# A change to a kernel

A Trainium2 kernel in raw Bass. Each change is traced through the code before it is run; then its result is given, and at the end why.

## The inputs

From the reference program:

~~~python
kernel_name = 'mk_xattn_seq_d1_seqx_r4_fa4a87'
_drawn_inputs = setup_inputs
def setup_inputs(seed: int=0):
    np.random.seed(seed)
    _w = jnp.asarray
    def _rec_inputs():
        import jax
        import jax.numpy as jnp
        _rk = jax.random.key(seed)
        x = -0.000125 + 0.9999 * jax.random.normal(jax.random.fold_in(_rk, 1), (16, 128, 1024), jnp.float32)
        _lenS = 128 - jax.random.randint(jax.random.fold_in(_rk, 7), (16,), 0, max(1, 128 // 4) + 1, jnp.int32)
        _lenS2 = 128 - jax.random.randint(jax.random.fold_in(_rk, 8), (16,), 0, max(1, 128 // 4) + 1, jnp.int32)
        _ctx_4096P = jax.random.normal(jax.random.fold_in(_rk, 11), (16, 16, 1024), jnp.float32)
        _ctx_4096c = jax.random.dirichlet(jax.random.fold_in(_rk, 511), 0.3 * jnp.ones((16,), jnp.float32), (16, 128))
        _ctx_4096t = jnp.einsum('bsk,bkd->bsd', _ctx_4096c, _ctx_4096P)
        _ctx_4096t = _ctx_4096t * jax.lax.rsqrt(jnp.mean(jnp.square(_ctx_4096t)) + 1e-12) * 0.953939
        ctx_4096 = -1.52775e-05 + 0.999936 * (_ctx_4096t + 0.3 * jax.random.normal(jax.random.fold_in(_rk, 611), (16, 128, 1024), jnp.float32))
        return (x, ctx_4096)
    x, ctx_4096 = _rec_inputs()
    def _L0_xattn_setup():
        import jax, jax.numpy as jnp
        import numpy as np
        B, C, N, H = (16, 128, 1024, 8)
        key = jax.random.key(seed)
        ks = jax.random.split(key, 10)
        s = 0.02
        return {'rgb_emb': jax.random.normal(ks[0], (B, C, N), jnp.float32), 'geo_emb': jax.random.normal(ks[1], (B, C, N), jnp.float32), 'wq_rgb': jax.random.normal(ks[2], (C, C), jnp.float32) * s, 'wk_rgb': jax.random.normal(ks[3], (C, C), jnp.float32) * s, 'wv_rgb': jax.random.normal(ks[4], (C, C), jnp.float32) * s, 'wq_point': jax.random.normal(ks[5], (C, C), jnp.float32) * s, 'wk_point': jax.random.normal(ks[6], (C, C), jnp.float32) * s, 'wv_point': jax.random.normal(ks[7], (C, C), jnp.float32) * s, 'proj_r2p': jax.random.normal(ks[8], (C, C), jnp.float32) * s, 'proj_p2r': jax.random.normal(ks[9], (C, C), jnp.float32) * s}
    _L0_xattn_all = _L0_xattn_setup()
    _L0_xattn_in = {k: v for k, v in _L0_xattn_all.items() if k in ('wq_rgb', 'wk_rgb', 'wv_rgb', 'wq_point', 'wk_point', 'wv_point', 'proj_r2p', 'proj_p2r')}
    del _L0_xattn_all
    return {'x': x, 'ctx_4096': ctx_4096, 'L0_xattn_wq_rgb': _L0_xattn_in['wq_rgb'], 'L0_xattn_wk_rgb': _L0_xattn_in['wk_rgb'], 'L0_xattn_wv_rgb': _L0_xattn_in['wv_rgb'], 'L0_xattn_wq_point': _L0_xattn_in['wq_point'], 'L0_xattn_wk_point': _L0_xattn_in['wk_point'], 'L0_xattn_wv_point': _L0_xattn_in['wv_point'], 'L0_xattn_proj_r2p': _L0_xattn_in['proj_r2p'], 'L0_xattn_proj_p2r': _L0_xattn_in['proj_p2r']}
def setup_inputs(seed=0):
    import zlib
    import numpy as np
    out = dict(_drawn_inputs(seed))
    spreads = {}
    factors = {'L0_xattn_wq_rgb': 8.0,
     'L0_xattn_wk_rgb': 8.0,
     'L0_xattn_wv_rgb': 5.733,
     'L0_xattn_wq_point': 8.0,
     'L0_xattn_wk_point': 8.0,
     'L0_xattn_wv_point': 6.041,
     'L0_xattn_proj_r2p': 5.559,
     'L0_xattn_proj_p2r': 5.836}
    for name, (base, spread) in spreads.items():
        noise = np.random.default_rng([zlib.crc32(name.encode()), seed]).standard_normal(out[name].shape)
        drawn = base * np.exp(spread * noise) if base else spread * noise
        out[name] = jnp.asarray(drawn.astype(out[name].dtype))
    for name, factor in factors.items():
        out[name] = (out[name] * factor).astype(out[name].dtype)
    return out
~~~

## The kernel

This version passes the check below.

~~~python
from contextlib import ExitStack
import concourse.bass as bass
from concourse import mybir
F32 = mybir.dt.float32
F32R = mybir.dt.float32r
ALU = mybir.AluOpType
ACT = mybir.ActivationFunctionType
P = 128
HEADS = 8
TILE = 128
BANK = 512
QUAD = 32
RAW_SLOTS = 6
SPLIT_SLOTS = 3
OUT_SLOTS = 5
PAIRS = 2
OFF_HEAD = -3.0e38
WARM = 42
WQR, WKR, WKP, WQP, PP, PR, WVP, WVR = range(8)
VECTOR_PAIRS = ((5, 6), (8, 9), (11, 12), (14, 15))
def bass_cross_channel_attention(nc: bass.Bass, x, ctx, weights, out):
    B, C, N = x.shape
    D = C // HEADS
    SCALE = float(D) ** -0.5
    HALF = N // 2
    TILES = N // TILE
    QUADS = P // QUAD
    on_vector = [b for pair in VECTOR_PAIRS for b in pair]
    on_tensor = [b for b in range(B) if b not in on_vector]
    assert C == P and HALF == BANK and B == 16 and on_tensor[0] == 0
    with ExitStack() as stack:
        def sb(name, shape, dt=F32):
            return stack.enter_context(nc.sbuf_tensor(name, shape, dt))
        def psum(name, shape):
            return stack.enter_context(nc.psum_tensor(name, shape, F32))
        def sem(name):
            return stack.enter_context(nc.semaphore(name))
        xz = sb("xz", [P, PAIRS, 2, N])
        gz = sb("gz", [P, PAIRS, 2, N])
        xt = sb("xt", [P, 2, N])
        gt = sb("gt", [P, 2, N])
        x_raw = sb("x_raw", [P, RAW_SLOTS, N])
        g_raw = sb("g_raw", [P, RAW_SLOTS, N])
        x_hi = sb("x_hi", [P, SPLIT_SLOTS, N], F32R)
        x_lo = sb("x_lo", [P, SPLIT_SLOTS, N], F32R)
        g_hi = sb("g_hi", [P, SPLIT_SLOTS, N], F32R)
        g_lo = sb("g_lo", [P, SPLIT_SLOTS, N], F32R)
        out_sb = sb("out_sb", [P, OUT_SLOTS, N])
        gram_hi = sb("gram_hi", [P, P], F32R)
        gram_lo = sb("gram_lo", [P, P], F32R)
        uv = sb("uv", [P, 2, P])
        scores = sb("scores", [P, 2, P])
        min_neg = sb("min_neg", [P, 2])
        expd = sb("expd", [P, 2, P])
        row_sum = sb("row_sum", [P, 2])
        row_inv = sb("row_inv", [P, 2])
        probs = sb("probs", [P, 2, P])
        y_sb = sb("y_sb", [P, 2, P])
        t_hi = sb("t_hi", [P, 2, 2, P], F32R)
        t_lo = sb("t_lo", [P, 2, 2, P], F32R)
        w_sb = sb("w_sb", [P, 8, P])
        wu_hi = sb("wu_hi", [P, 2, P], F32R)
        wu_lo = sb("wu_lo", [P, 2, P], F32R)
        warm = sb("warm", [P, P], mybir.dt.bfloat16)
        ident2 = sb("ident2", [P, 2, P])
        head_mask = sb("head_mask", [P, P])
        out_ps = psum("out_ps", [P, N])
        xt_ps = psum("xt_ps", [P, BANK])
        gt_ps = psum("gt_ps", [P, BANK])
        gram_bank = psum("gram_bank", [P, BANK])
        uv_bank = psum("uv_bank", [P, BANK])
        sy_bank = psum("sy_bank", [P, BANK])
        t_bank = psum("t_bank", [P, BANK])
        gram_ps = gram_bank[:, 0:P]
        uv_ps = uv_bank[:, 0:2 * P]
        s_ps = sy_bank[:, 0:2 * P]
        y_ps = sy_bank[:, 2 * P:4 * P]
        t_ps = t_bank[:, 0:2 * P]
        x_first = sem("x_first")
        g_first = sem("g_first")
        xz_loaded = [sem(f"xz_loaded{s}") for s in range(PAIRS)]
        gz_loaded = [sem(f"gz_loaded{s}") for s in range(PAIRS)]
        x_loaded = [sem(f"x_loaded{s}") for s in range(RAW_SLOTS)]
        g_loaded = [sem(f"g_loaded{s}") for s in range(RAW_SLOTS)]
        out_stored = [sem(f"out_stored{s}") for s in range(OUT_SLOTS)]
        last_stored = [sem(f"last_stored{half}") for half in range(2)]
        w_loaded = sem("w_loaded")
        wu_loaded = sem("wu_loaded")
        warm_ready = sem("warm_ready")
        wu_hi_ready = sem("wu_hi_ready")
        wu_lo_ready = sem("wu_lo_ready")
        ident_ready = sem("ident_ready")
        mask_ready = sem("mask_ready")
        xt_done = sem("xt_done")
        gt_done = sem("gt_done")
        xt_copied = sem("xt_copied")
        xt_turned = sem("xt_turned")
        gt_ready = sem("gt_ready")
        gram_done = sem("gram_done")
        gram_hi_ready = sem("gram_hi_ready")
        gram_lo_ready = sem("gram_lo_ready")
        uv_done = sem("uv_done")
        uv_copied = sem("uv_copied")
        s_done = sem("s_done")
        s_masked = sem("s_masked")
        exp_done = sem("exp_done")
        inv_done = sem("inv_done")
        probs_ready = sem("probs_ready")
        y_done = sem("y_done")
        y_copied = sem("y_copied")
        t_done = sem("t_done")
        t_summed = sem("t_summed")
        t_hi_ready = sem("t_hi_ready")
        t_lo_ready = sem("t_lo_ready")
        x_hi_ready = sem("x_hi_ready")
        g_hi_ready = sem("g_hi_ready")
        x_lo_ready = sem("x_lo_ready")
        g_lo_ready = sem("g_lo_ready")
        half_done = sem("half_done")
        half_copied = sem("half_copied")
        x_turn = x.rearrange("b (a k) (q m) -> q k (b a) m", a=QUADS, q=QUADS)
        g_turn = ctx.rearrange("b (a k) (q m) -> q k (b a) m", a=QUADS, q=QUADS)
        def load_turned(eng, src, dst, loaded, pair, quads):
            first = VECTOR_PAIRS[pair][0]
            for q in quads:
                into = dst[q * QUAD:(q + 1) * QUAD, pair % PAIRS, :, :]
                eng.dma_start(into.rearrange("p e (a m) -> p (e a) m", a=QUADS),
                              src[q][:, QUADS * first:QUADS * (first + 2), :]).then_inc(loaded[pair % PAIRS], 16)
        def pair_turned(eng, pair):
            eng.wait_ge(xt_turned, 4 * pair + 4)
            eng.wait_ge(gt_ready, 2 * VECTOR_PAIRS[pair][1] + 2)
        def x_turned_half(eng, b, half):
            if b in on_vector:
                eng.wait_ge(xt_turned, 2 * on_vector.index(b) + 1 + half)
            else:
                eng.wait_ge(xt_copied, 2 * on_tensor.index(b) + 1 + half)
        issued_in = {2 + 2 * pair if pair < PAIRS else VECTOR_PAIRS[pair - PAIRS][1] + 1: pair
                     for pair in range(len(VECTOR_PAIRS))}
        first, second = slice(0, HALF), slice(HALF, N)
        def plain_loaded(eng, b, loaded):
            eng.wait_ge(loaded[b % RAW_SLOTS], 16 * (b // RAW_SLOTS) + 16)
        block = stack.enter_context(nc.Block())
        @block.gpsimd
        def _(pool):
            nc.gpsimd.memset(ident2[:, :, :], 0.0).then_inc(ident_ready, 1)
            pool.wait_ge(ident_ready, 1)
            nc.gpsimd.affine_select(out=ident2[:, :, :], in_=ident2[:, :, :], compare_op=ALU.not_equal, fill=1.0,
                                    base=0, pattern=[[0, 2], [-1, P]], channel_multiplier=1).then_inc(ident_ready, 1)
            nc.gpsimd.memset(head_mask[:, :], 0.0).then_inc(mask_ready, 1)
            pool.wait_ge(mask_ready, 1)
            mask = head_mask[:, :].rearrange("p (h d) -> p h d", h=HEADS)
            nc.gpsimd.affine_select(out=mask, in_=mask, compare_op=ALU.is_ge, fill=OFF_HEAD, base=0,
                                    pattern=[[-D, HEADS], [0, D]], channel_multiplier=1).then_inc(mask_ready, 1)
            pool.wait_ge(mask_ready, 2)
            nc.gpsimd.affine_select(out=mask, in_=mask, compare_op=ALU.is_ge, fill=OFF_HEAD, base=D - 1,
                                    pattern=[[D, HEADS], [0, D]], channel_multiplier=-1).then_inc(mask_ready, 1)
            for b in range(B):
                raw_slot, slot = b % RAW_SLOTS, b % SPLIT_SLOTS
                if b >= SPLIT_SLOTS:
                    pool.wait_ge(half_done, 2 * (b - SPLIT_SLOTS) + 2)
                pool.wait_ge(x_hi_ready, b + 1)
                nc.gpsimd.tensor_tensor(x_lo[:, slot, :], x_raw[:, raw_slot, :], x_hi[:, slot, :].bitcast(F32),
                                        ALU.subtract).then_inc(x_lo_ready, 1)
                pool.wait_ge(g_hi_ready, b + 1)
                nc.gpsimd.tensor_tensor(g_lo[:, slot, :], g_raw[:, raw_slot, :], g_hi[:, slot, :].bitcast(F32),
                                        ALU.subtract).then_inc(g_lo_ready, 1)
        @block.sync
        def _(sp):
            def load_plain(b):
                slot = b % RAW_SLOTS
                sp.dma_start(x_raw[:, slot, :], x[b]).then_inc(x_loaded[slot], 16)
                sp.dma_start(g_raw[:, slot, :], ctx[b]).then_inc(g_loaded[slot], 16)
            def store(b):
                sp.wait_ge(half_copied, 2 * b + 2)
                sp.dma_start(out[b], out_sb[:, b % OUT_SLOTS, :]).then_inc(out_stored[b % OUT_SLOTS], 16)
            sp.dma_start(x_raw[:, 0, first], x[0][:, first]).then_inc(x_first, 16)
            sp.dma_start(x_raw[:, 0, second], x[0][:, second]).then_inc(x_loaded[0], 16)
            load_plain(1)
            sp.dma_start(w_sb[:, WQR:WKR + 1, :], weights[:, WQR:WKR + 1, :]).then_inc(wu_loaded, 16)
            load_plain(2)
            sp.dma_start(w_sb[:, WKP:, :], weights[:, WKP:, :]).then_inc(w_loaded, 16)
            load_plain(3)
            load_plain(4)
            for i in range(2, B + 4):
                for b in range(5, B):
                    if i == max(2, b - 1 if b in on_vector else b - 3):
                        if b >= RAW_SLOTS:
                            sp.wait_ge(x_lo_ready, b - RAW_SLOTS + 1)
                            sp.wait_ge(g_lo_ready, b - RAW_SLOTS + 1)
                        load_plain(b)
                x_pair, g_pair = issued_in.get(i), issued_in.get(i - 1)
                if x_pair is not None:
                    if x_pair >= PAIRS:
                        pair_turned(sp, x_pair - PAIRS)
                    load_turned(sp, x_turn, xz, xz_loaded, x_pair, (0, 1))
                if g_pair is not None:
                    load_turned(sp, g_turn, gz, gz_loaded, g_pair, (0, 1))
                if i >= 5:
                    store(i - 5)
            for half in range(2):
                sp.wait_ge(half_copied, 2 * B - 1 + half)
                cols = slice(half * HALF, (half + 1) * HALF)
                sp.dma_start(out[B - 1][:, cols], out_sb[:, (B - 1) % OUT_SLOTS, cols]).then_inc(last_stored[half], 16)
            for s in range(OUT_SLOTS):
                sp.wait_ge(out_stored[s], 16 * len(range(s, B - 1, OUT_SLOTS)))
            for half in range(2):
                sp.wait_ge(last_stored[half], 16)
        @block.tensor
        def _(pe):
            def turn(b, half, raw, first_loaded, loaded, ps, done):
                if b == 0 and half == 0:
                    pe.wait_ge(first_loaded, 16)
                else:
                    plain_loaded(pe, b, loaded)
                for t in range(TILES // 2):
                    cols = slice(half * HALF + t * TILE, half * HALF + (t + 1) * TILE)
                    last = nc.tensor.transpose(ps[:, t * TILE:(t + 1) * TILE], raw[:, b % RAW_SLOTS, cols],
                                               ident2[:, 0, :])
                last.then_inc(done, 1)
            def turn_half(b, half):
                n = on_tensor.index(b)
                if n or half:
                    pe.wait_ge(xt_copied, 2 * n + half)
                turn(b, half, x_raw, x_first, x_loaded, xt_ps, xt_done)
                if n or half:
                    pe.wait_ge(gt_ready, 2 * b + 1 if half else 2 * on_tensor[n - 1] + 2)
                turn(b, half, g_raw, g_first, g_loaded, gt_ps, gt_done)
            def gram_half(b, half):
                x_turned_half(pe, b, half)
                pe.wait_ge(gt_ready, 2 * b + 1 + half)
                if half == 0 and b >= 1:
                    pe.wait_ge(gram_lo_ready, b)
                for t in range(half * TILES // 2, (half + 1) * TILES // 2):
                    cols = slice(t * TILE, (t + 1) * TILE)
                    last = nc.tensor.matmul(gram_ps, xt[:, b % 2, cols], gt[:, b % 2, cols], start=(t == 0),
                                            stop=(t == TILES - 1))
                if half == 1:
                    last.then_inc(gram_done, 1)
            def last_parts(b, half, first=0, end=6):
                slot = b % SPLIT_SLOTS
                cols = slice(half * HALF, (half + 1) * HALF)
                parts = [(t_hi, 0, x_hi), (t_hi, 1, g_hi), (t_hi, 0, x_lo), (t_hi, 1, g_lo), (t_lo, 0, x_hi), (t_lo, 1, g_hi)]
                if half == 0:
                    pe.wait_ge(t_hi_ready, b + 1)
                if first == 0 and b >= 1:
                    pe.wait_ge(half_copied, 2 * (b - 1) + 1 + half)
                for n in range(first, end):
                    w, which, moving = parts[n]
                    if half == 0 and n == 2:
                        pe.wait_ge(x_lo_ready, b + 1)
                        pe.wait_ge(g_lo_ready, b + 1)
                    if half == 0 and n == 4:
                        pe.wait_ge(t_lo_ready, b + 1)
                    last = nc.tensor.matmul(out_ps[:, cols], w[:, b % 2, which, :], moving[:, slot, cols], start=(n == 0),
                                            stop=(n == len(parts) - 1))
                if end == len(parts):
                    last.then_inc(half_done, 1)
            def uv_product(s):
                pe.wait_ge(gram_lo_ready, s + 1)
                if s == 0:
                    pe.wait_ge(wu_lo_ready, 1)
                else:
                    pe.wait_ge(uv_copied, s)
                nc.tensor.matmul(uv_ps, gram_hi[:, :], wu_hi[:, :, :], start=True, stop=False)
                nc.tensor.matmul(uv_ps, gram_hi[:, :], wu_lo[:, :, :], start=False, stop=False)
                nc.tensor.matmul(uv_ps, gram_lo[:, :], wu_hi[:, :, :], start=False, stop=True).then_inc(uv_done, 1)
            def y_product(y):
                if y >= 1:
                    pe.wait_ge(y_copied, y)
                pe.wait_ge(probs_ready, y + 1)
                for a, wv in enumerate((WVP, WVR)):
                    last = nc.tensor.matmul(y_ps[:, a * P:(a + 1) * P], probs[:, a, :], w_sb[:, wv, :],
                                            start=True, stop=True)
                last.then_inc(y_done, 1)
            pe.wait_ge(warm_ready, 1)
            for _ in range(WARM):
                nc.tensor.matmul(out_ps[:, 0:P], warm[:, :], warm[:, :], start=True, stop=True)
            pe.wait_ge(ident_ready, 2)
            for i in range(B + 4):
                g, s, y, l = i - 1, i - 2, i - 3, i - 4
                if l >= 0:
                    if l != B - 2:
                        last_parts(l, 0)
                    if l < B - 3 or l == B - 1:
                        last_parts(l, 1)
                if 0 <= s < B and l >= 0:
                    uv_product(s)
                if i in on_tensor:
                    turn_half(i, 0)
                if 0 <= s < B and l < 0:
                    uv_product(s)
                if 0 <= y < B and i not in on_tensor:
                    y_product(y)
                if i == B + 2:
                    last_parts(B - 2, 1, 0, 3)
                if 0 <= g < B:
                    gram_half(g, 0)
                if 0 <= y < B and i in on_tensor:
                    y_product(y)
                if i in on_tensor:
                    turn_half(i, 1)
                if 0 <= y < B:
                    pe.wait_ge(y_copied, y + 1)
                    if y >= 1:
                        pe.wait_ge(t_lo_ready, y)
                    nc.tensor.matmul(t_ps[:, 0:P], y_sb[:, 1, :], w_sb[:, PR, :], start=True, stop=True)
                    nc.tensor.matmul(t_ps[:, P:2 * P], y_sb[:, 0, :], w_sb[:, PP, :], start=True,
                                     stop=True).then_inc(t_done, 1)
                if i == B + 2:
                    last_parts(B - 2, 1, 3, 6)
                if 0 <= g < B:
                    gram_half(g, 1)
                if 0 <= s < B:
                    pe.wait_ge(uv_copied, s + 1)
                    if s == 0:
                        pe.wait_ge(w_loaded, 16)
                    else:
                        pe.wait_ge(s_masked, 2 * s)
                    nc.tensor.matmul(s_ps[:, 0:P], uv[:, 0, :], w_sb[:, WKP, :], start=True, stop=True)
                    nc.tensor.matmul(s_ps[:, P:2 * P], w_sb[:, WQP, :], uv[:, 1, :], start=True,
                                     stop=True).then_inc(s_done, 1)
                if i == B + 1:
                    last_parts(B - 3, 1)
                    last_parts(B - 2, 0)
        @block.scalar
        def _(act):
            def split_hi(b, raw, loaded, hi, hi_ready):
                plain_loaded(act, b, loaded)
                if b == 0:
                    act.wait_ge(x_first, 16)
                    act.wait_ge(g_first, 16)
                if b >= SPLIT_SLOTS:
                    act.wait_ge(half_done, 2 * (b - SPLIT_SLOTS) + 2)
                nc.scalar.copy(hi[:, b % SPLIT_SLOTS, :], raw[:, b % RAW_SLOTS, :]).then_inc(hi_ready, 1)
            def evacuate(b, half):
                act.wait_ge(half_done, 2 * b + 1 + half)
                if half == 0 and b >= OUT_SLOTS:
                    act.wait_ge(out_stored[b % OUT_SLOTS], 16 * (b // OUT_SLOTS))
                cols = slice(half * HALF, (half + 1) * HALF)
                nc.scalar.copy(out_sb[:, b % OUT_SLOTS, cols], out_ps[:, cols]).then_inc(half_copied, 1)
            def copy_xt(b, half):
                act.wait_ge(xt_done, 2 * on_tensor.index(b) + 1 + half)
                if b >= 2:
                    act.wait_ge(gram_done, b - 1)
                nc.scalar.copy(xt[:, b % 2, half * HALF:(half + 1) * HALF], xt_ps[:, :]).then_inc(xt_copied, 1)
            nc.scalar.dma_start(g_raw[:, 0, first], ctx[0][:, first]).then_inc(g_first, 16)
            nc.scalar.dma_start(g_raw[:, 0, second], ctx[0][:, second]).then_inc(g_loaded[0], 16)
            for i in range(B + 4):
                s, y, l = i - 2, i - 3, i - 4
                x_pair, g_pair = issued_in.get(i), issued_in.get(i - 1)
                if 0 <= s < B:
                    act.wait_ge(gram_done, s + 1)
                    if s >= 1:
                        act.wait_ge(uv_done, s)
                    nc.scalar.copy(gram_hi[:, :], gram_ps).then_inc(gram_hi_ready, 1)
                if 0 <= y < B:
                    if y >= 1:
                        act.wait_ge(probs_ready, y)
                    for a in range(2):
                        act.wait_ge(s_masked, 2 * y + 1 + a)
                        nc.scalar.activation(expd[:, a, :], scores[:, a, :], ACT.Exp,
                                             bias=min_neg[:, a:a + 1], scale=-1.0,
                                             accum_out=row_sum[:, a:a + 1]).then_inc(exp_done, 1)
                if 0 <= s < B:
                    split_hi(s, x_raw, x_loaded, x_hi, x_hi_ready)
                if x_pair is not None:
                    if x_pair >= PAIRS:
                        pair_turned(act, x_pair - PAIRS)
                    load_turned(act, x_turn, xz, xz_loaded, x_pair, (2,))
                if g_pair is not None:
                    load_turned(act, g_turn, gz, gz_loaded, g_pair, (2,))
                if l >= 0:
                    evacuate(l, 0)
                if l >= 0 and l not in (B - 3, B - 2):
                    evacuate(l, 1)
                if 0 <= s < B:
                    act.wait_ge(uv_done, s + 1)
                    if s >= 1:
                        act.wait_ge(s_done, s)
                    nc.scalar.copy(uv[:, :, :], uv_ps.rearrange("p (a c) -> p a c", a=2)).then_inc(uv_copied, 1)
                if i in on_tensor:
                    copy_xt(i, 0)
                if 0 <= s < B:
                    split_hi(s, g_raw, g_loaded, g_hi, g_hi_ready)
                if x_pair is not None:
                    load_turned(act, x_turn, xz, xz_loaded, x_pair, (3,))
                if g_pair is not None:
                    load_turned(act, g_turn, gz, gz_loaded, g_pair, (3,))
                if i in on_tensor:
                    copy_xt(i, 1)
                if 0 <= y < B:
                    act.wait_ge(t_summed, y + 1)
                    if y >= 2:
                        act.wait_ge(half_done, 2 * y - 2)
                    nc.scalar.copy(t_hi[:, y % 2, :, :], t_ps.rearrange("p (a c) -> p a c", a=2)).then_inc(t_hi_ready, 1)
                if l in (B - 3, B - 2):
                    evacuate(l, 1)
                if i == 1:
                    act.wait_ge(wu_loaded, 16)
                    nc.scalar.copy(wu_hi[:, :, :], w_sb[:, WQR:WKR + 1, :]).then_inc(wu_hi_ready, 1)
        @block.vector
        def _(dve):
            def turn_half(b, half, src, loaded, dst, turned):
                n = on_vector.index(b)
                pair, at = n // 2, n % 2
                dve.wait_ge(loaded[pair % PAIRS], 64 * (pair // PAIRS) + 64)
                dve.wait_ge(gram_done, b - 1)
                blocks = src[:, pair % PAIRS, at, :].rearrange("p (a j i) -> p j a i", a=QUADS, i=QUAD)
                first = half * TILES // 2
                cols = slice(half * HALF, (half + 1) * HALF)
                nc.vector.transpose(dst[:, b % 2, cols].rearrange("p (j a k) -> p j a k", a=QUADS, k=QUAD),
                                    blocks[:, first:first + TILES // 2, :, :]).then_inc(turned, 1)
            def copy_gt(b, half):
                dve.wait_ge(gt_done, 2 * on_tensor.index(b) + 1 + half)
                if b >= 2:
                    dve.wait_ge(gram_done, b - 1)
                nc.vector.tensor_copy(gt[:, b % 2, half * HALF:(half + 1) * HALF], gt_ps[:, :]).then_inc(gt_ready, 1)
            nc.vector.memset(warm[:, :], 0.0).then_inc(warm_ready, 1)
            dve.wait_ge(ident_ready, 2)
            dve.wait_ge(mask_ready, 3)
            t_both = t_ps.rearrange("p (a c) -> p a c", a=2)
            for i in range(B + 3):
                g, y = i - 2, i - 3
                small_on = 0 <= y < B
                if small_on:
                    dve.wait_ge(s_done, y + 1)
                    for a in range(2):
                        nc.vector.tensor_tensor_reduce(out=scores[:, a, :], in0=s_ps[:, a * P:(a + 1) * P],
                                                       in1=head_mask[:, :], scale=-SCALE, scalar=3.0e38, op0=ALU.add,
                                                       op1=ALU.min, accum_out=min_neg[:, a:a + 1]).then_inc(s_masked, 1)
                if i == 2:
                    dve.wait_ge(wu_hi_ready, 1)
                    nc.vector.tensor_tensor(wu_lo[:, :, :], w_sb[:, WQR:WKR + 1, :], wu_hi[:, :, :].bitcast(F32),
                                            ALU.subtract).then_inc(wu_lo_ready, 1)
                if 0 <= g < B:
                    dve.wait_ge(gram_hi_ready, g + 1)
                    if g >= 1:
                        dve.wait_ge(uv_done, g)
                    nc.vector.tensor_tensor(gram_lo[:, :], gram_ps, gram_hi[:, :].bitcast(F32),
                                            ALU.subtract).then_inc(gram_lo_ready, 1)
                if i in on_vector:
                    turn_half(i, 0, xz, xz_loaded, xt, xt_turned)
                if small_on:
                    dve.wait_ge(exp_done, 2 * y + 2)
                    nc.vector.reciprocal(row_inv[:, :], row_sum[:, :]).then_inc(inv_done, 1)
                    dve.wait_ge(inv_done, y + 1)
                    if y >= 1:
                        dve.wait_ge(y_done, y)
                    nc.vector.tensor_tensor(probs[:, :, :], expd[:, :, :],
                                            row_inv[:, :].unsqueeze(2).to_broadcast([P, 2, P]),
                                            ALU.mult).then_inc(probs_ready, 1)
                if i in on_vector:
                    turn_half(i, 0, gz, gz_loaded, gt, gt_ready)
                    turn_half(i, 1, xz, xz_loaded, xt, xt_turned)
                if i in on_tensor:
                    copy_gt(i, 0)
                if small_on:
                    dve.wait_ge(y_done, y + 1)
                    if y >= 1:
                        dve.wait_ge(t_done, y)
                    nc.vector.tensor_copy(y_sb[:, :, :], y_ps.rearrange("p (a c) -> p a c", a=2)).then_inc(y_copied, 1)
                if i in on_vector:
                    turn_half(i, 1, gz, gz_loaded, gt, gt_ready)
                if small_on:
                    dve.wait_ge(t_done, y + 1)
                    nc.vector.tensor_tensor(t_both, t_both, ident2[:, :, :], ALU.add).then_inc(t_summed, 1)
                if i in on_tensor:
                    copy_gt(i, 1)
                if small_on:
                    dve.wait_ge(t_hi_ready, y + 1)
                    if y >= 2:
                        dve.wait_ge(half_done, 2 * y - 2)
                    nc.vector.tensor_tensor(t_lo[:, y % 2, :, :], t_both, t_hi[:, y % 2, :, :].bitcast(F32),
                                            ALU.subtract).then_inc(t_lo_ready, 1)
def kernel(**inputs):
    import numpy as _np
    import concourse.bacc as _bacc
    from concourse import mybir as _mybir
    from concourse.bass_utils import run_bass_kernel_spmd as _run
    w = {name[len("L0_xattn_"):]: _np.asarray(a) for name, a in inputs.items() if name.startswith("L0_xattn_")}
    packed = [w["wq_rgb"].T, w["wk_rgb"].T, w["wk_point"].T, w["wq_point"].T, w["proj_p2r"].T, w["proj_r2p"].T,
              w["wv_point"], w["wv_rgb"]]
    arrays = {
        "in_x_dram": _np.ascontiguousarray(inputs["x"]),
        "in_ctx_dram": _np.ascontiguousarray(inputs["ctx_4096"]),
        "in_weights_dram": _np.ascontiguousarray(_np.stack(packed, axis=1)),
    }
    nc = _bacc.Bacc("TRN2", target_bir_lowering=False, num_devices=1)
    args = [nc.dram_tensor(name, a.shape, _mybir.dt.from_np(a.dtype), kind="ExternalInput").ap()
            for name, a in arrays.items()]
    out = nc.dram_tensor("out_0_dram", arrays["in_x_dram"].shape, _mybir.dt.float32, kind="ExternalOutput").ap()
    bass_cross_channel_attention(nc, *args, out)
    r = _run(nc, [arrays], core_ids=[0])
    return r.results[0]["out_0_dram"]
~~~

## The check

Each version is built for the chip and then run in the instruction-level simulator with its race detector on. The run must end, and the outputs must be finite and agree with the reference within bounds. A version can fail by a data race, a semaphore race, a deadlock, NaN or inf, wrong values, a read of memory that it has not written, or a refusal by the build. The simulator fills memory that was never written with NaN and refuses most reads of bytes that still belong to an earlier tile. The race detector takes semaphore waits and drains, with what follows from them, as order. Queue order serves between TensorE's matmuls and transposes, except in the row-tile case below; on another engine it does not order a compute instruction's write after an earlier compute instruction's read, whatever the distance. It also counts as data races, when nothing orders them, two engines on one PSUM bank and 32-partition quadrant, reads included; two matmuls from different row tiles of one tiling mode into one bank and quadrant; and two Pool instructions in which different Q7 cores both read or both write the same 16 partitions, the cores being counted from each operand's start partition. A wait on an engine's compute instruction covers its earlier compute instructions. Most reads of SBUF or PSUM bytes last written under another tensor's name are refused, padding included.

## Change 1, to the kernel above

~~~diff
--- before.py
+++ after.py
@@ -15,7 +15,7 @@
 OUT_SLOTS = 5
 PAIRS = 2
 OFF_HEAD = -3.0e38
-WARM = 42
+WARM = 36
 WQR, WKR, WKP, WQP, PP, PR, WVP, WVR = range(8)
 VECTOR_PAIRS = ((5, 6), (8, 9), (11, 12), (14, 15))
 def bass_cross_channel_attention(nc: bass.Bass, x, ctx, weights, out):
@@ -74,6 +74,7 @@
         gram_ps = gram_bank[:, 0:P]
         uv_ps = uv_bank[:, 0:2 * P]
         s_ps = sy_bank[:, 0:2 * P]
+        last_s_ps = xt_ps[:, 0:2 * P]
         y_ps = sy_bank[:, 2 * P:4 * P]
         t_ps = t_bank[:, 0:2 * P]
         x_first = sem("x_first")
@@ -83,7 +84,7 @@
         x_loaded = [sem(f"x_loaded{s}") for s in range(RAW_SLOTS)]
         g_loaded = [sem(f"g_loaded{s}") for s in range(RAW_SLOTS)]
         out_stored = [sem(f"out_stored{s}") for s in range(OUT_SLOTS)]
-        last_stored = [sem(f"last_stored{half}") for half in range(2)]
+        last_stored = [sem(f"last_stored{part}") for part in range(3)]
         w_loaded = sem("w_loaded")
         wu_loaded = sem("wu_loaded")
         warm_ready = sem("warm_ready")
@@ -118,6 +119,8 @@
         g_lo_ready = sem("g_lo_ready")
         half_done = sem("half_done")
         half_copied = sem("half_copied")
+        quarter_done = sem("quarter_done")
+        quarter_copied = sem("quarter_copied")
         x_turn = x.rearrange("b (a k) (q m) -> q k (b a) m", a=QUADS, q=QUADS)
         g_turn = ctx.rearrange("b (a k) (q m) -> q k (b a) m", a=QUADS, q=QUADS)
         def load_turned(eng, src, dst, loaded, pair, quads):
@@ -137,6 +140,7 @@
         issued_in = {2 + 2 * pair if pair < PAIRS else VECTOR_PAIRS[pair - PAIRS][1] + 1: pair
                      for pair in range(len(VECTOR_PAIRS))}
         first, second = slice(0, HALF), slice(HALF, N)
+        third, fourth = slice(HALF, HALF + HALF // 2), slice(HALF + HALF // 2, N)
         def plain_loaded(eng, b, loaded):
             eng.wait_ge(loaded[b % RAW_SLOTS], 16 * (b // RAW_SLOTS) + 16)
         block = stack.enter_context(nc.Block())
@@ -197,14 +201,17 @@
                     load_turned(sp, g_turn, gz, gz_loaded, g_pair, (0, 1))
                 if i >= 5:
                     store(i - 5)
-            for half in range(2):
-                sp.wait_ge(half_copied, 2 * B - 1 + half)
-                cols = slice(half * HALF, (half + 1) * HALF)
-                sp.dma_start(out[B - 1][:, cols], out_sb[:, (B - 1) % OUT_SLOTS, cols]).then_inc(last_stored[half], 16)
+            last_slot = (B - 1) % OUT_SLOTS
+            sp.wait_ge(half_copied, 2 * B - 1)
+            sp.dma_start(out[B - 1][:, first], out_sb[:, last_slot, first]).then_inc(last_stored[0], 16)
+            sp.wait_ge(quarter_copied, 1)
+            sp.dma_start(out[B - 1][:, third], out_sb[:, last_slot, third]).then_inc(last_stored[1], 16)
+            sp.wait_ge(quarter_copied, 2)
+            sp.dma_start(out[B - 1][:, fourth], out_sb[:, last_slot, fourth]).then_inc(last_stored[2], 16)
             for s in range(OUT_SLOTS):
                 sp.wait_ge(out_stored[s], 16 * len(range(s, B - 1, OUT_SLOTS)))
-            for half in range(2):
-                sp.wait_ge(last_stored[half], 16)
+            for part in range(3):
+                sp.wait_ge(last_stored[part], 16)
         @block.tensor
         def _(pe):
             def turn(b, half, raw, first_loaded, loaded, ps, done):
@@ -236,15 +243,15 @@
                                             stop=(t == TILES - 1))
                 if half == 1:
                     last.then_inc(gram_done, 1)
-            def last_parts(b, half, first=0, end=6):
+            def last_product(b, half, start=0, end=6):
                 slot = b % SPLIT_SLOTS
                 cols = slice(half * HALF, (half + 1) * HALF)
                 parts = [(t_hi, 0, x_hi), (t_hi, 1, g_hi), (t_hi, 0, x_lo), (t_hi, 1, g_lo), (t_lo, 0, x_hi), (t_lo, 1, g_hi)]
-                if half == 0:
+                if half == 0 and start == 0:
                     pe.wait_ge(t_hi_ready, b + 1)
-                if first == 0 and b >= 1:
+                if start == 0 and b >= 1:
                     pe.wait_ge(half_copied, 2 * (b - 1) + 1 + half)
-                for n in range(first, end):
+                for n in range(start, end):
                     w, which, moving = parts[n]
                     if half == 0 and n == 2:
                         pe.wait_ge(x_lo_ready, b + 1)
@@ -255,6 +262,15 @@
                                             stop=(n == len(parts) - 1))
                 if end == len(parts):
                     last.then_inc(half_done, 1)
+            def last_quarter(cols):
+                b = B - 1
+                slot = b % SPLIT_SLOTS
+                parts = [(t_hi, 0, x_hi), (t_hi, 1, g_hi), (t_hi, 0, x_lo), (t_hi, 1, g_lo), (t_lo, 0, x_hi), (t_lo, 1, g_hi)]
+                pe.wait_ge(half_copied, 2 * b)
+                for n, (w, which, moving) in enumerate(parts):
+                    last = nc.tensor.matmul(out_ps[:, cols], w[:, b % 2, which, :], moving[:, slot, cols], start=(n == 0),
+                                            stop=(n == len(parts) - 1))
+                last.then_inc(quarter_done, 1)
             def uv_product(s):
                 pe.wait_ge(gram_lo_ready, s + 1)
                 if s == 0:
@@ -276,52 +292,64 @@
             for _ in range(WARM):
                 nc.tensor.matmul(out_ps[:, 0:P], warm[:, :], warm[:, :], start=True, stop=True)
             pe.wait_ge(ident_ready, 2)
-            for i in range(B + 4):
+            def t_product(y):
+                pe.wait_ge(y_copied, y + 1)
+                if y >= 1:
+                    pe.wait_ge(t_lo_ready, y)
+                nc.tensor.matmul(t_ps[:, 0:P], y_sb[:, 1, :], w_sb[:, PR, :], start=True, stop=True)
+                nc.tensor.matmul(t_ps[:, P:2 * P], y_sb[:, 0, :], w_sb[:, PP, :], start=True,
+                                 stop=True).then_inc(t_done, 1)
+            def s_product(s, ps):
+                pe.wait_ge(uv_copied, s + 1)
+                if s == 0:
+                    pe.wait_ge(w_loaded, 16)
+                else:
+                    pe.wait_ge(s_masked, 2 * s)
+                nc.tensor.matmul(ps[:, 0:P], uv[:, 0, :], w_sb[:, WKP, :], start=True, stop=True)
+                nc.tensor.matmul(ps[:, P:2 * P], w_sb[:, WQP, :], uv[:, 1, :], start=True,
+                                 stop=True).then_inc(s_done, 1)
+            for i in range(B + 1):
                 g, s, y, l = i - 1, i - 2, i - 3, i - 4
                 if l >= 0:
-                    if l != B - 2:
-                        last_parts(l, 0)
-                    if l < B - 3 or l == B - 1:
-                        last_parts(l, 1)
-                if 0 <= s < B and l >= 0:
+                    last_product(l, 0)
+                    if l != B - 4:
+                        last_product(l, 1)
                     uv_product(s)
                 if i in on_tensor:
                     turn_half(i, 0)
-                if 0 <= s < B and l < 0:
+                if s >= 0 and l < 0:
                     uv_product(s)
-                if 0 <= y < B and i not in on_tensor:
+                if y >= 0 and i not in on_tensor:
                     y_product(y)
-                if i == B + 2:
-                    last_parts(B - 2, 1, 0, 3)
-                if 0 <= g < B:
+                if g >= 0:
                     gram_half(g, 0)
-                if 0 <= y < B and i in on_tensor:
+                if y >= 0 and i in on_tensor:
                     y_product(y)
                 if i in on_tensor:
                     turn_half(i, 1)
-                if 0 <= y < B:
-                    pe.wait_ge(y_copied, y + 1)
-                    if y >= 1:
-                        pe.wait_ge(t_lo_ready, y)
-                    nc.tensor.matmul(t_ps[:, 0:P], y_sb[:, 1, :], w_sb[:, PR, :], start=True, stop=True)
-                    nc.tensor.matmul(t_ps[:, P:2 * P], y_sb[:, 0, :], w_sb[:, PP, :], start=True,
-                                     stop=True).then_inc(t_done, 1)
-                if i == B + 2:
-                    last_parts(B - 2, 1, 3, 6)
-                if 0 <= g < B:
+                if y >= 0:
+                    t_product(y)
+                if g >= 0:
                     gram_half(g, 1)
-                if 0 <= s < B:
-                    pe.wait_ge(uv_copied, s + 1)
-                    if s == 0:
-                        pe.wait_ge(w_loaded, 16)
-                    else:
-                        pe.wait_ge(s_masked, 2 * s)
-                    nc.tensor.matmul(s_ps[:, 0:P], uv[:, 0, :], w_sb[:, WKP, :], start=True, stop=True)
-                    nc.tensor.matmul(s_ps[:, P:2 * P], w_sb[:, WQP, :], uv[:, 1, :], start=True,
-                                     stop=True).then_inc(s_done, 1)
-                if i == B + 1:
-                    last_parts(B - 3, 1)
-                    last_parts(B - 2, 0)
+                if s >= 0:
+                    s_product(s, s_ps)
+            last_product(B - 4, 1)
+            uv_product(B - 1)
+            last_product(B - 3, 0, 0, 3)
+            y_product(B - 2)
+            pe.wait_ge(xt_copied, 2 * len(on_tensor))
+            s_product(B - 1, last_s_ps)
+            last_product(B - 3, 0, 3, 6)
+            t_product(B - 2)
+            last_product(B - 3, 1)
+            y_product(B - 1)
+            last_product(B - 2, 0, 0, 3)
+            t_product(B - 1)
+            last_product(B - 2, 0, 3, 6)
+            last_product(B - 2, 1)
+            last_product(B - 1, 0)
+            last_quarter(third)
+            last_quarter(fourth)
         @block.scalar
         def _(act):
             def split_hi(b, raw, loaded, hi, hi_ready):
@@ -345,23 +373,36 @@
                 nc.scalar.copy(xt[:, b % 2, half * HALF:(half + 1) * HALF], xt_ps[:, :]).then_inc(xt_copied, 1)
             nc.scalar.dma_start(g_raw[:, 0, first], ctx[0][:, first]).then_inc(g_first, 16)
             nc.scalar.dma_start(g_raw[:, 0, second], ctx[0][:, second]).then_inc(g_loaded[0], 16)
-            for i in range(B + 4):
+            def gram_high(s):
+                act.wait_ge(gram_done, s + 1)
+                if s >= 1:
+                    act.wait_ge(uv_done, s)
+                nc.scalar.copy(gram_hi[:, :], gram_ps).then_inc(gram_hi_ready, 1)
+            def exponents(y):
+                if y >= 1:
+                    act.wait_ge(probs_ready, y)
+                for a in range(2):
+                    act.wait_ge(s_masked, 2 * y + 1 + a)
+                    nc.scalar.activation(expd[:, a, :], scores[:, a, :], ACT.Exp, bias=min_neg[:, a:a + 1], scale=-1.0,
+                                         accum_out=row_sum[:, a:a + 1]).then_inc(exp_done, 1)
+            def copy_uv(s):
+                act.wait_ge(uv_done, s + 1)
+                if s >= 1:
+                    act.wait_ge(s_done, s)
+                nc.scalar.copy(uv[:, :, :], uv_ps.rearrange("p (a c) -> p a c", a=2)).then_inc(uv_copied, 1)
+            def t_high(y):
+                act.wait_ge(t_summed, y + 1)
+                if y >= 2:
+                    act.wait_ge(half_done, 2 * y - 2)
+                nc.scalar.copy(t_hi[:, y % 2, :, :], t_ps.rearrange("p (a c) -> p a c", a=2)).then_inc(t_hi_ready, 1)
+            for i in range(B + 1):
                 s, y, l = i - 2, i - 3, i - 4
                 x_pair, g_pair = issued_in.get(i), issued_in.get(i - 1)
-                if 0 <= s < B:
-                    act.wait_ge(gram_done, s + 1)
-                    if s >= 1:
-                        act.wait_ge(uv_done, s)
-                    nc.scalar.copy(gram_hi[:, :], gram_ps).then_inc(gram_hi_ready, 1)
-                if 0 <= y < B:
-                    if y >= 1:
-                        act.wait_ge(probs_ready, y)
-                    for a in range(2):
-                        act.wait_ge(s_masked, 2 * y + 1 + a)
-                        nc.scalar.activation(expd[:, a, :], scores[:, a, :], ACT.Exp,
-                                             bias=min_neg[:, a:a + 1], scale=-1.0,
-                                             accum_out=row_sum[:, a:a + 1]).then_inc(exp_done, 1)
-                if 0 <= s < B:
+                if s >= 0:
+                    gram_high(s)
+                if y >= 0:
+                    exponents(y)
+                if s >= 0:
                     split_hi(s, x_raw, x_loaded, x_hi, x_hi_ready)
                 if x_pair is not None:
                     if x_pair >= PAIRS:
@@ -371,16 +412,13 @@
                     load_turned(act, g_turn, gz, gz_loaded, g_pair, (2,))
                 if l >= 0:
                     evacuate(l, 0)
-                if l >= 0 and l not in (B - 3, B - 2):
+                if l >= 0 and l != B - 4:
                     evacuate(l, 1)
-                if 0 <= s < B:
-                    act.wait_ge(uv_done, s + 1)
-                    if s >= 1:
-                        act.wait_ge(s_done, s)
-                    nc.scalar.copy(uv[:, :, :], uv_ps.rearrange("p (a c) -> p a c", a=2)).then_inc(uv_copied, 1)
+                if s >= 0:
+                    copy_uv(s)
                 if i in on_tensor:
                     copy_xt(i, 0)
-                if 0 <= s < B:
+                if s >= 0:
                     split_hi(s, g_raw, g_loaded, g_hi, g_hi_ready)
                 if x_pair is not None:
                     load_turned(act, x_turn, xz, xz_loaded, x_pair, (3,))
@@ -388,16 +426,28 @@
                     load_turned(act, g_turn, gz, gz_loaded, g_pair, (3,))
                 if i in on_tensor:
                     copy_xt(i, 1)
-                if 0 <= y < B:
-                    act.wait_ge(t_summed, y + 1)
-                    if y >= 2:
-                        act.wait_ge(half_done, 2 * y - 2)
-                    nc.scalar.copy(t_hi[:, y % 2, :, :], t_ps.rearrange("p (a c) -> p a c", a=2)).then_inc(t_hi_ready, 1)
-                if l in (B - 3, B - 2):
-                    evacuate(l, 1)
+                if y >= 0:
+                    t_high(y)
                 if i == 1:
                     act.wait_ge(wu_loaded, 16)
                     nc.scalar.copy(wu_hi[:, :, :], w_sb[:, WQR:WKR + 1, :]).then_inc(wu_hi_ready, 1)
+            gram_high(B - 1)
+            exponents(B - 2)
+            copy_uv(B - 1)
+            evacuate(B - 4, 1)
+            split_hi(B - 1, x_raw, x_loaded, x_hi, x_hi_ready)
+            evacuate(B - 3, 0)
+            exponents(B - 1)
+            t_high(B - 2)
+            split_hi(B - 1, g_raw, g_loaded, g_hi, g_hi_ready)
+            evacuate(B - 3, 1)
+            evacuate(B - 2, 0)
+            t_high(B - 1)
+            evacuate(B - 2, 1)
+            evacuate(B - 1, 0)
+            for quarter, cols in enumerate((third, fourth)):
+                act.wait_ge(quarter_done, quarter + 1)
+                nc.scalar.copy(out_sb[:, (B - 1) % OUT_SLOTS, cols], out_ps[:, cols]).then_inc(quarter_copied, 1)
         @block.vector
         def _(dve):
             def turn_half(b, half, src, loaded, dst, turned):
@@ -419,59 +469,81 @@
             dve.wait_ge(ident_ready, 2)
             dve.wait_ge(mask_ready, 3)
             t_both = t_ps.rearrange("p (a c) -> p a c", a=2)
-            for i in range(B + 3):
+            def mask_scores(y, ps):
+                dve.wait_ge(s_done, y + 1)
+                for a in range(2):
+                    nc.vector.tensor_tensor_reduce(out=scores[:, a, :], in0=ps[:, a * P:(a + 1) * P],
+                                                   in1=head_mask[:, :], scale=-SCALE, scalar=3.0e38, op0=ALU.add,
+                                                   op1=ALU.min, accum_out=min_neg[:, a:a + 1]).then_inc(s_masked, 1)
+            def gram_low(g):
+                dve.wait_ge(gram_hi_ready, g + 1)
+                if g >= 1:
+                    dve.wait_ge(uv_done, g)
+                nc.vector.tensor_tensor(gram_lo[:, :], gram_ps, gram_hi[:, :].bitcast(F32),
+                                        ALU.subtract).then_inc(gram_lo_ready, 1)
+            def normalise(y):
+                dve.wait_ge(exp_done, 2 * y + 2)
+                nc.vector.reciprocal(row_inv[:, :], row_sum[:, :]).then_inc(inv_done, 1)
+                dve.wait_ge(inv_done, y + 1)
+                if y >= 1:
+                    dve.wait_ge(y_done, y)
+                nc.vector.tensor_tensor(probs[:, :, :], expd[:, :, :],
+                                        row_inv[:, :].unsqueeze(2).to_broadcast([P, 2, P]),
+                                        ALU.mult).then_inc(probs_ready, 1)
+            def copy_y(y):
+                dve.wait_ge(y_done, y + 1)
+                if y >= 1:
+                    dve.wait_ge(t_done, y)
+                nc.vector.tensor_copy(y_sb[:, :, :], y_ps.rearrange("p (a c) -> p a c", a=2)).then_inc(y_copied, 1)
+            def sum_t(y):
+                dve.wait_ge(t_done, y + 1)
+                nc.vector.tensor_tensor(t_both, t_both, ident2[:, :, :], ALU.add).then_inc(t_summed, 1)
+            def t_low(y):
+                dve.wait_ge(t_hi_ready, y + 1)
+                if y >= 2:
+                    dve.wait_ge(half_done, 2 * y - 2)
+                nc.vector.tensor_tensor(t_lo[:, y % 2, :, :], t_both, t_hi[:, y % 2, :, :].bitcast(F32),
+                                        ALU.subtract).then_inc(t_lo_ready, 1)
+            for i in range(B + 1):
                 g, y = i - 2, i - 3
-                small_on = 0 <= y < B
-                if small_on:
-                    dve.wait_ge(s_done, y + 1)
-                    for a in range(2):
-                        nc.vector.tensor_tensor_reduce(out=scores[:, a, :], in0=s_ps[:, a * P:(a + 1) * P],
-                                                       in1=head_mask[:, :], scale=-SCALE, scalar=3.0e38, op0=ALU.add,
-                                                       op1=ALU.min, accum_out=min_neg[:, a:a + 1]).then_inc(s_masked, 1)
+                if y >= 0:
+                    mask_scores(y, s_ps)
                 if i == 2:
                     dve.wait_ge(wu_hi_ready, 1)
                     nc.vector.tensor_tensor(wu_lo[:, :, :], w_sb[:, WQR:WKR + 1, :], wu_hi[:, :, :].bitcast(F32),
                                             ALU.subtract).then_inc(wu_lo_ready, 1)
-                if 0 <= g < B:
-                    dve.wait_ge(gram_hi_ready, g + 1)
-                    if g >= 1:
-                        dve.wait_ge(uv_done, g)
-                    nc.vector.tensor_tensor(gram_lo[:, :], gram_ps, gram_hi[:, :].bitcast(F32),
-                                            ALU.subtract).then_inc(gram_lo_ready, 1)
+                if g >= 0:
+                    gram_low(g)
                 if i in on_vector:
                     turn_half(i, 0, xz, xz_loaded, xt, xt_turned)
-                if small_on:
-                    dve.wait_ge(exp_done, 2 * y + 2)
-                    nc.vector.reciprocal(row_inv[:, :], row_sum[:, :]).then_inc(inv_done, 1)
-                    dve.wait_ge(inv_done, y + 1)
-                    if y >= 1:
-                        dve.wait_ge(y_done, y)
-                    nc.vector.tensor_tensor(probs[:, :, :], expd[:, :, :],
-                                            row_inv[:, :].unsqueeze(2).to_broadcast([P, 2, P]),
-                                            ALU.mult).then_inc(probs_ready, 1)
+                if y >= 0:
+                    normalise(y)
                 if i in on_vector:
                     turn_half(i, 0, gz, gz_loaded, gt, gt_ready)
                     turn_half(i, 1, xz, xz_loaded, xt, xt_turned)
                 if i in on_tensor:
                     copy_gt(i, 0)
-                if small_on:
-                    dve.wait_ge(y_done, y + 1)
-                    if y >= 1:
-                        dve.wait_ge(t_done, y)
-                    nc.vector.tensor_copy(y_sb[:, :, :], y_ps.rearrange("p (a c) -> p a c", a=2)).then_inc(y_copied, 1)
+                if y >= 0:
+                    copy_y(y)
                 if i in on_vector:
                     turn_half(i, 1, gz, gz_loaded, gt, gt_ready)
-                if small_on:
-                    dve.wait_ge(t_done, y + 1)
-                    nc.vector.tensor_tensor(t_both, t_both, ident2[:, :, :], ALU.add).then_inc(t_summed, 1)
+                if y >= 0:
+                    sum_t(y)
                 if i in on_tensor:
                     copy_gt(i, 1)
-                if small_on:
-                    dve.wait_ge(t_hi_ready, y + 1)
-                    if y >= 2:
-                        dve.wait_ge(half_done, 2 * y - 2)
-                    nc.vector.tensor_tensor(t_lo[:, y % 2, :, :], t_both, t_hi[:, y % 2, :, :].bitcast(F32),
-                                            ALU.subtract).then_inc(t_lo_ready, 1)
+                if y >= 0:
+                    t_low(y)
+            gram_low(B - 1)
+            mask_scores(B - 2, s_ps)
+            normalise(B - 2)
+            copy_y(B - 2)
+            mask_scores(B - 1, last_s_ps)
+            sum_t(B - 2)
+            normalise(B - 1)
+            t_low(B - 2)
+            copy_y(B - 1)
+            sum_t(B - 1)
+            t_low(B - 1)
 def kernel(**inputs):
     import numpy as _np
     import concourse.bacc as _bacc
~~~

### Trace

1. Hunks in diff order.
- `WARM` goes from 42 to 36 (warm matmuls into `out_ps[:, 0:P]`).
- `last_s_ps = xt_ps[:, 0:2 * P]` is a new view of the `xt_ps` bank.
- `last_stored` gets three semaphores; `quarter_done` and `quarter_copied` are new.
- `third` is 512:768 and `fourth` is 768:1024.
- The sync queue stores the last batch as one half and two quarters.
- `last_parts` becomes `last_product` (`start`, `end`), with a `start == 0` guard on the `t_hi_ready` wait; `last_quarter` is added.
- The PE loop stops after i = 16, and an explicit tail follows.
- The ACT and DVE bodies become helpers, with loops to i = 16 and explicit tails.

2. Names and operands. `first` is a closed-over slice in the sync body and on ACT; the rename to `start` removes a shadow in PE only. Every helper is defined before use. `third` and `fourth` are 256 fp32 columns wide, legal for one matmul in one bank. `WARM` only shortens a run of zero products whose bank is later restarted with `start=(n == 0)`. Closed.

3. Main loop ends at i = 16: g = 15, s = 14, y = 13, l = 12. PE runs `last_product(12, 0)` (`half_done` 25), then `if l != B - 4` skips half 1, then `uv_product(14)`, y 13, gram 15 and s 14. ACT matches: `l != B - 4` skips `evacuate(12, 1)`. At earlier i, l ≤ 11, both halves run as before. In the old loop the conditions `0 <= s < B` held through i = 17; at i ≤ 16 the new `s >= 0` is the same. No lost trip in the main part.

4. Do the three tails deadlock? The PE tail is followed with counts.
- `last_product(12, 1)` needs `half_copied` 24, given by `evacuate(11, 1)` at i = 15; `half_done` becomes 26.
- `uv_product(15)` needs `gram_lo_ready` 16: ACT `gram_high(15)` waits `gram_done` 16 and `uv_done` 15, both met, and DVE `gram_low(15)` follows.
- `last_product(13, 0, 0, 3)` needs `t_hi_ready` 14, `half_copied` 25 and lo counts 14, all from i ≤ 16.
- `y_product(14)` needs `probs_ready` 15: DVE `mask_scores(14)` (`s_done` 15), ACT `exponents(14)`, DVE `normalise(14)`. Met.
- `s_product(15)` needs `uv_copied` 16 (ACT `copy_uv(15)`, next after `exponents(14)`) and `s_masked` 30. Met.
- `last_product(13, 0, 3, 6)` needs `t_lo_ready` 14; `half_done` 27. `t_product(14)` needs `y_copied` 15. Met.

5. Second part of the tail.
- `last_product(13, 1)` needs `half_copied` 26, `evacuate(12, 1)`; `half_done` 28.
- `y_product(15)` needs `probs_ready` 16: ACT passes `evacuate(13, 0)` (27), `exponents(15)` needs `s_masked` 32, which DVE gives after `s_done` 16. DVE `sum_t(14)` needs `t_done` 15, already issued. Met.
- `last_product(14, 0, 0, 3)`: `t_hi_ready` 15, `half_copied` 27. `t_product(15)`: `y_copied` 16 and `t_lo_ready` 15. Met.
- `half_done` 29 and 30 need `half_copied` 28 from `evacuate(13, 1)`; `last_product(15, 0)` needs `t_hi_ready` 16, `t_lo_ready` 16 and lo counts 16. ACT reaches `t_high(15)` after `evacuate(14, 0)` at 29.
- Quarters need `half_copied` 30. Sync: `store(14)` waits 30, then 31, then `quarter_copied` 1 and 2. No wait asks for `half_done` 32. The deadlock suspicion closes.

6. Is `last_s_ps` safe? Its bank was last read by ACT `copy_xt(13, 1)`, the 16th increment. PE waits `xt_copied` `2 * len(on_tensor)` = 16 before `s_product(15, last_s_ps)`. DVE reads after `s_done` 16, and nobody else uses the bank afterwards. It also keeps that write off `sy_bank`, where DVE `copy_y(14)` is reading. Closed by the `xt_copied` wait.

7. Reused SBUF in the tail. `scores`: `mask_scores(15)` follows DVE's own wait `exp_done` 30. `expd`: `exponents(15)` waits `probs_ready` 15. `y_sb`: `copy_y(15)` waits `t_done` 15. `t_hi` slot 1: `t_high(15)` waits `half_done` 28, the last use of batch 13. `t_lo(15)` likewise. Slot 0 of `x_hi` for batch 15 waits `half_done` 26, the end of batch 12. `uv`: `copy_uv(15)` waits `s_done` 15. All close.

8. PSUM rewrites elsewhere. `y_product(15)` waits `y_copied` 15, and `t_product(15)` waits `t_lo_ready` 15, which follows ACT's `t_high(14)` through `t_hi_ready` 15. `last_product(15, 0)` writes columns 0:512 after `half_copied` 29. ACT `evacuate(15, 0)` reads that bank while PE is already on columns 512:1024, another bank. Closed.

9. Do the two quarters share a bank? `out_ps` is [128, 1024] fp32; 512 columns are 2048 bytes, one bank. Columns 512:768 and 768:1024 both lie in the second bank, on all four quadrants.
 PE: `last_quarter(third)` ends with `last.then_inc(quarter_done, 1)`; `last_quarter(fourth)` then waits only `pe.wait_ge(half_copied, 2 * b)` = 30, already met by `evacuate(14, 1)`.
 ACT: `act.wait_ge(quarter_done, quarter + 1)` with quarter 0 passes at 1, then `nc.scalar.copy(out_sb[...], out_ps[:, cols])` reads 512:768.

10. Is there an order between that ACT read and the six matmuls of the fourth quarter? PE to ACT: the read waits only for `quarter_done` 1, given before those matmuls; 2 would be needed to follow them. ACT to PE: the read signals `quarter_copied`, and only the sync queue waits on it; PE never does. So both edges are missing. The Trainium skill's PSUM page states that two engines on one bank and quadrant at once collide even at disjoint columns, a TensorE write against a ScalarE read included, and asks for guarding by bank × quadrant. The old code moved this half as one unit behind `half_done`, so no such pair existed. PE can proceed straight from the third to the fourth quarter while ACT copies.

11. Weighing. Counts run through, the moved score bank is guarded, and no stale or unwritten read appears. The single fault is the ACT copy of `third` unordered with PE's writes to `fourth` in the same bank; it lies on every schedule as a missing order, and the check counts it as a data race. The forecast is a data race in the last batch's second half.

Verdict before the run: it fails with a data race (chance of passing: 4 in 100).

### Result

The version failed with a data race.

~~~text
PsumBankConflict: PSUM bank conflict (core 0): Activation READ(out_ps) and the earlier PE WRITE(out_ps) both use PSUM bank 1, partitions 0-31, and nothing orders them: the earlier instruction is PE instruction #634 and engine Activation is only synchronized with PE instructions through #628.
Prior Instruction I-1263 :  PE Matmult out=[dt.float32@out_ps_set+768:[[1024, 128], [1, 256]]] in=[dt.float32r@g_hi_set+768:[[3072, 128], [1, 256]], dt.float32r@t_lo_set+384:[[512, 128], [1, 128]]] start_tensor_calc=False stop_tensor_calc=True tile_size=(128, 128) tile_position=(0, 0)  update:S[quarter_done]++1
Current Instruction I-1721 : ACT TensorCopy wait:S[quarter_done]>=1 out=[dt.float32@out_sb_set+512:[[5120, 128], [1, 256]]] in=[dt.float32@out_ps_set+512:[[1024, 128], [1, 256]]]  update:S[quarter_copied]++1
~~~

## Why change 1 failed

Another version passed the same check. Against the failing version:

~~~diff
--- before.py
+++ after.py
@@ -262,13 +262,12 @@
                                             stop=(n == len(parts) - 1))
                 if end == len(parts):
                     last.then_inc(half_done, 1)
-            def last_quarter(cols):
+            def last_quarter(cols, ps):
                 b = B - 1
                 slot = b % SPLIT_SLOTS
                 parts = [(t_hi, 0, x_hi), (t_hi, 1, g_hi), (t_hi, 0, x_lo), (t_hi, 1, g_lo), (t_lo, 0, x_hi), (t_lo, 1, g_hi)]
-                pe.wait_ge(half_copied, 2 * b)
                 for n, (w, which, moving) in enumerate(parts):
-                    last = nc.tensor.matmul(out_ps[:, cols], w[:, b % 2, which, :], moving[:, slot, cols], start=(n == 0),
+                    last = nc.tensor.matmul(ps, w[:, b % 2, which, :], moving[:, slot, cols], start=(n == 0),
                                             stop=(n == len(parts) - 1))
                 last.then_inc(quarter_done, 1)
             def uv_product(s):
@@ -348,8 +347,10 @@
             last_product(B - 2, 0, 3, 6)
             last_product(B - 2, 1)
             last_product(B - 1, 0)
-            last_quarter(third)
-            last_quarter(fourth)
+            pe.wait_ge(half_copied, 2 * B - 2)
+            last_quarter(third, out_ps[:, third])
+            pe.wait_ge(gt_ready, 2 * on_tensor[-1] + 2)
+            last_quarter(fourth, gt_ps[:, 0:HALF // 2])
         @block.scalar
         def _(act):
             def split_hi(b, raw, loaded, hi, hi_ready):
@@ -445,9 +446,9 @@
             t_high(B - 1)
             evacuate(B - 2, 1)
             evacuate(B - 1, 0)
-            for quarter, cols in enumerate((third, fourth)):
+            for quarter, (cols, ps) in enumerate(((third, out_ps[:, third]), (fourth, gt_ps[:, 0:HALF // 2]))):
                 act.wait_ge(quarter_done, quarter + 1)
-                nc.scalar.copy(out_sb[:, (B - 1) % OUT_SLOTS, cols], out_ps[:, cols]).then_inc(quarter_copied, 1)
+                nc.scalar.copy(out_sb[:, (B - 1) % OUT_SLOTS, cols], ps).then_inc(quarter_copied, 1)
         @block.vector
         def _(dve):
             def turn_half(b, half, src, loaded, dst, turned):
~~~

`out_ps` columns 512:1024 are one 2 KiB bank, bank 1, so `third` and `fourth` share it on all four quadrants. `last_quarter(third)` ends with `last.then_inc(quarter_done, 1)`. The only wait before the six matmuls of `fourth` is `pe.wait_ge(half_copied, 2 * b)`, that is 30, already met, so PE runs on. ACT's copy of `third` waits only for `quarter_done` 1, and PE never waits on `quarter_copied`. Hence ACT is synchronised through PE #628, while #634, six matmuls later at offset 768, has no order against the read at 512. The message and the Trainium skill's PSUM page give the deciding rule: two engines on one bank and quadrant need an order, even at disjoint columns.

The repair sends the fourth quarter to another bank, `last_quarter(fourth, gt_ps[:, 0:HALF // 2])`, and ACT reads it from there. `pe.wait_ge(gt_ready, 2 * on_tensor[-1] + 2)`, which is 28, puts those writes after `copy_gt(13, 1)`, the bank's last reader. This cures the fault: the two quarters never share a bank. In the kernel before change 1, one half moved as a unit behind `half_done`.

A chip would likely be harmed (not run): that page reports a collision error with status 1004 and mostly wrong read data.

The trace in hindsight. Step 10 decided it, resting on step 9's bank arithmetic; the message names the same pair, the ACT read at 512 and the PE write at 768.

Step 5 has one false count: "`half_done` 29 and 30 need `half_copied` 28". `half_done` 29 closes batch 14's first half, whose only such wait is `half_copied` 27, as the same step says earlier; only 30 needs 28. The no-deadlock finding stands.

The passing version keeps the tail's order and the `last_s_ps` view and passes, which settles for the check the deadlock doubt and the doubts of steps 6 to 8.

To carry over. When a PSUM evacuation is split into smaller pieces, check whether the pieces share a bank and quadrant; if so, and the reader of the previous piece does not itself wait for the next piece's writes, the writer of the next piece needs a wait on that reader, or a different bank.
